# A change to a kernel

A Trainium2 kernel in raw Bass. Each change is traced through the code before it is run; then its result is given, and at the end why.

## The inputs

The reference program's inputs, by name, type and shape:

~~~text
L0_attn_x: float32 [4, 1024, 1024]
L0_attn_Wq: float32 [1024, 1024]
L0_attn_Wv: float32 [1024, 1024]
L0_attn_Wg: float32 [1024, 1024]
L0_attn_Wo: float32 [1024, 1024]
L0_attn_beta: float32 [16]
L0_attn_ln_g: float32 [1024]
L0_attn_ln_b: float32 [1024]
L0_ffn_router_w: float32 [64, 1024]
L0_ffn_w1: float32 [64, 384, 1024]
L0_ffn_v1: float32 [64, 384, 1024]
L0_ffn_w2: float32 [64, 384, 1024]
~~~

## The kernel

This version passes the check below. Parts that the changes do not touch are left out, as marked.

~~~python
from contextlib import ExitStack
import numpy as np
import concourse.bass as bass
from concourse import mybir
F32 = mybir.dt.float32
F32R = mybir.dt.float32r
I32 = mybir.dt.int32
ALU = mybir.AluOpType
ACT = mybir.ActivationFunctionType
AX_X = mybir.AxisListType.X
P = 128
TB = 512
NT = TB // P
SLOTS = 128
TOPK = 8
SEL = 64
EPB = 10
EARLY = 3
PIECES = 6
NEG = -3.0e38
EPS = 1e-5
def build(nc, x, proj_w, ew, router, lam_in, g_in, b_in, out, batches, seq, experts):
    D = x.shape[1]
    KC = D // P
    FF = ew.shape[3] * 4 // (KC * 2)
    FC = FF // P
    NTOK = batches * seq
    NB = NTOK // TB
    assert seq == 2 * TB and KC == 8 and experts == (NB - 2) * EPB + EARLY + 1 and experts <= SEL
    PW = ew.shape[3]
    PK = KC // 4
    assert PW == PK * 2 * FF == FC * (D // 2)
    XW = D + SEL
    HT = 2 * TB * batches
    NPJ = 4 * KC
    RN = 1.0 / D
    ctx = ExitStack()
    with ctx:
        sem_of = {}
        def sem(name):
            sem_of[name] = ctx.enter_context(nc.semaphore(name))
            return sem_of[name]
        top = [0]
        slab_bytes = 212640
        slab = ctx.enter_context(nc.sbuf_tensor("slab", [P, slab_bytes // 4], F32))
        slab_at = nc.sbuf_base - slab_bytes
        def place(name, shape, dt, at=None):
            size = int(np.prod(shape[1:])) * 4
            if at is None:
                at = top[0]
                top[0] += size
            assert at + size <= slab_bytes, (name, at, size)
            t = nc.alloc_sbuf_tensor_at(name, shape, dt, offset=slab_at + at, align_bytes=4)
            return t
# ... lines 55 to 70 left out
        xT_hi = place("xT_hi", [P, KC, TB], F32R)
        xT_lo = place("xT_lo", [P, KC, TB], F32R)
# ... lines 73 to 78 left out
        pw_raw = place("pw_raw", [P, 2, KC, P], F32)
        pw_hi = place("pw_hi", [P, 2, KC, P], F32R)
        pw_lo = place("pw_lo", [P, 2, KC, P], F32R)
        rt_both = place("rt_both", [P, 2, 2, KC, P], F32R)
        pw2_hi, pw2_lo = rt_both[:, 0, :, :, :], rt_both[:, 1, :, :, :]
        rt_hi, rt_lo = pw2_hi, pw2_lo
# ... lines 85 to 95 left out
        xraw = place("xraw", [P, 2, KC, P], F32, at_o)
# ... lines 97 to 143 left out
        psX = ctx.enter_context(nc.psum_tensor("psX", [P, 2, TB], F32))
        psH = ctx.enter_context(nc.psum_tensor("psH", [P, 2, TB], F32))
        psY = ctx.enter_context(nc.psum_tensor("psY", [P, 2, TB], F32))
        psA = ctx.enter_context(nc.psum_tensor("psA", [P, 2, TB], F32))
        chunks = lambda ps: ps[:, :, :].rearrange("p a (b c) -> p (a b) c", c=P)
        scratch = nc.dram_tensor("xn_scratch", (NTOK + P, XW), F32).ap()
        turned = nc.dram_tensor("xn_turned", (NTOK // P + 1, P, D), F32).ap()
        unused = nc.dram_tensor("unused", (2, P, 4), F32).ap()
# ... lines 152 to 170 left out
        s_phi, s_plo = sem("s_phi"), sem("s_plo")
# ... lines 172 to 187 left out
        s_pwhi, s_pwlo = sem("s_pwhi"), sem("s_pwlo")
# ... lines 189 to 228 left out
        N_PAR = 3
        NTILE = NTOK // P
        TKS = 6
        CS = 7
        def n1(j, mm, a):
            return NPJ * j + 4 * mm + a
        def half1(j, mm, a):
            return (NPJ // 2) * j + 2 * mm + a // 2
        def ng(j, m):
            return NPJ * j + 2 * KC + m
        def halfg(j, m):
            return (NPJ // 2) * j + KC + m // 2
        def n2(j, mm, w):
            return NPJ * j + 3 * KC + 2 * mm + w
        def half2(j, mm):
            return (NPJ // 2) * j + 3 * KC // 2 + mm
        def first_expert(j):
            return EPB * (j - 2) + EARLY
        def phases(eng, block):
            with eng.Fori(2, NB - 1) as j:
                block(j, first_expert(j), False)
            block(NB - 1, first_expert(NB - 1), True)
        def each_vq(eng, body):
            with eng.Fori(0, KC // 2) as mm:
                body(mm)
        def each_out(last, body):
            for i in range(KC // 2):
                body(i, not last or i < KC // 2 - 1)
        def tiles_under(p):
            k = 4 + 5 * (p // 4) + p % 4
            return ((), (k,)) if p % 4 < 3 else ((k,), (k + 1,))
        def group_of(k):
            return k // 2 if k < 2 * NT else k // NT + 2
        def tiles_of(g):
            return range(2 * g, 2 * g + 2) if g < 4 else range(NT * (g - 2), NT * (g - 1))
        def out_room(mm):
            return ((pw3_hi, pw3_lo), (pw_hi, pw_lo), (pw2_hi, pw2_lo), (pw3_hi, pw3_lo))[mm]
        def bank_out(j, i):
            return psH if isinstance(j, int) and j == 0 and i % 2 == 1 else psA
        def bank_of(k):
            return psA if k == 2 else psY if k == 3 else psX if k % 2 == 0 or k >= NTILE - KC else psH
        LISTED = 2 * (SLOTS // 8) - 1
        ROUNDS_OUT = (0, 1, 1, 2)
        ROUNDS_VQ = (3, 3, 3, 3)
        MERGE_G = (3, 3, 3, 3, 3, 1, 0, 0)
        def wait_alone(eng, semaphore, value):
            eng.wait_ge(semaphore, value)
            eng.sem_inc(s_passed, 1)
        block = ctx.enter_context(nc.Block())
        @block.sync
        def _(sp):
            def load_x(k):
                sp.dma_start(xt[:, k % 8, :], x[bass.ds(k * P, P), :]).then_inc(s_xld[k % 8], 16)
            def load_proj(j, r, known=False):
                if not known:
                    sp.wait_ge(s_pwlo, NPJ * j + r - 1)
                sp.dma_start(pw_raw[:, r % 2, :, :].rearrange("p k c -> p (k c)"),
                             proj_w[r, :, :]).then_inc(s_pw[r % 2], 16)
            def copy_x(i):
                sp.dma_start(out[bass.ds(i * P, P), :], x[bass.ds(i * P, P), :]
                             ).then_inc(s_x0 if i < NT else s_x1, 16)
            def store_w(q):
                wait_alone(sp, s_wm, q + 1)
                for s in range(NT):
                    sp.dma_start(scratch[bass.ds((NT * q + s) * P, P), D:XW],
                                 wt[:, q % 2, s, :]).then_inc(s_wst, 16)
            def router_step(k):
                if k > NT:
                    wait_alone(sp, s_praw, k - NT)
                    sp.dma_start(turned[k - 1, :, :], xraw[:, (k - 1) % 2, :, :].rearrange("p k c -> p (k c)")
                                 ).then_inc(s_tst[(k - 1) % 2], 16)
                if k + 1 < NTILE:
                    wait_alone(sp, s_xn, k + 2)
                    sp.dma_start(scratch[bass.ds((k + 1) * P, P), 0:D], xt[:, (k + 1) % 8, :]
                                 ).then_inc(s_xst[(k + 1) % 8], 16)
                if 8 <= k + 7 < NTILE:
                    sp.wait_ge(s_xst[(k - 1) % 8], 16 * ((k - 1) // 8 + 1))
                    wait_alone(sp, s_pT, k)
                    load_x(k + 7)
                if k % NT == 0 and k >= 2 * NT:
                    store_w(k // NT - 2)
            def load_piece(e, c, n_prev=None):
                if n_prev is not None:
                    sp.wait_ge(s_ewlo, n_prev)
                sp.dma_start(ew_raw[:, c % 3, :], ew[e, c, :, :]).then_inc(s_ew[c % 3], 16)
            def load_xn(tile):
                sp.dma_start(xn[:, :, :].rearrange("p k c -> p (k c)"),
                             turned[bass.ds(tile, 1), :, :].rearrange("a p c -> p (a c)")).then_inc(s_xnl, 16)
            def load_rest(e, cs=range(3)):
                for c in cs:
                    load_piece(e, 3 + c, PIECES * e + 1 + c)
            def load_first(e, cs=range(3)):
                for c in cs:
                    load_piece(e, c, PIECES * e - 2 + c)
            def next_xn(j, mm):
                sp.wait_ge(s_xlo, 4 * j + mm + 1)
                load_xn((j + 1) * NT + mm + 1)
# ... lines 326 to 408 left out
            def run(j, e0, last):
                def vq(mm):
                    for a in range(2, 6):
                        if a == 4:
                            load_rest(e0 + mm + 1)
                        sp.wait_ge(s_pwlo, n1(j, mm, a) + 1)
                        sp.dma_start(pw_raw[:, a % 2, :, :].rearrange("p k c -> p (k c)"),
                                     proj_w[4 * mm + a + 2, :, :]).then_inc(s_pw[a % 2], 16)
                    load_first(e0 + mm + 2)
                each_vq(sp, vq)
                for m in range(2, KC + 2):
                    sp.wait_ge(s_pwlo, ng(j, m) + 1)
                    sp.dma_start(pw_raw[:, m % 2, :, :].rearrange("p k c -> p (k c)"),
                                 proj_w[2 * KC + m + 2, :, :]).then_inc(s_pw[m % 2], 16)
# ... lines 423 to 430 left out
                def load_out(i):
                    sp.wait_ge(s_pwlo, NPJ * j + 3 * KC + i - 1)
                    sp.dma_start(pw_raw[:, i % 2, :, :].rearrange("p k c -> p (k c)"),
                                 proj_w[3 * KC + i, :, :]).then_inc(s_pw[i % 2], 16)
                load_out(4)
# ... lines 436 to 450 left out
                        load_out(11)
                    if more:
                        load_first(e0 + 8 + i)
                each_out(last, outp)
            phases(sp, run)
        @block.gpsimd
        def _(pool):
            pool.sem_inc(s_sum, 1)
            pool.memset(ident[:, :], 0.0).then_inc(s_const, 1)
            pool.wait_ge(s_const, 1)
            pool.affine_select(out=ident[:, :], in_=ident[:, :], compare_op=ALU.not_equal, fill=1.0, base=0,
                               pattern=[[-1, P]], channel_multiplier=1).then_inc(s_const, 1)
            def inv_std(g):
                pool.wait_ge(s_bn, 3 * g + 3)
                q, c = tiles_of(g)[0] // NT, slice(tiles_of(g)[0] % NT, tiles_of(g)[-1] % NT + 1)
                n = len(tiles_of(g))
                pool.tensor_tensor(rs[:, q % 2, c], ve[:, q % 2, c], half[:, 0:n], ALU.pow).then_inc(s_rs, 1)
            pool.wait_ge(s_vconst, 1)
            inv_std(0)
            inv_std(1)
            pool.wait_ge(s_nm, 2)
            for n in range(2):
                pool.wait_ge(s_pw[n], 16)
                pool.tensor_copy(pw_hi[:, n, :, :], pw_raw[:, n, :, :]).then_inc(s_pwhi, 1)
            inv_std(2)
            pool.memset(wt[:, :, :, :], 0.0)
            pool.memset(tok6[:, :, :], 0.0)
            pool.memset(mk[:, :, :], 0.0)
            pool.memset(ln6[:, :, :], 0.0).then_inc(s_clear, 1)
            inv_std(3)
            for h in range(2):
                pool.wait_ge(s_const, h + 2)
                pool.iota(key_iota[h * SEL:(h + 1) * SEL, :], pattern=[[-1, HT // 2]],
                          base=HT - h * (HT // 2), channel_multiplier=0).then_inc(s_const, 1)
            pool.wait_ge(s_const, 4)
            pool.dma_start(unused[0, :, :], half[:, :]).then_inc(s_sc, 16)
            pool.dma_start(unused[1, :, :], half[:, :]).then_inc(s_acc, 16)
            pool.wait_ge(s_acc, 16)
            pool.dma_start(unused[1, :, :], half[:, :]).then_inc(s_acc, 16)
            def gather(e):
                pool.tensor_copy(g_idx[:, :], idx[:, bass.ds(e, 1)]).then_inc(s_gi, 1)
                wait_alone(pool, s_gi, e + 1)
                pool.indirect_dma_start(xg[:, :], None, scratch,
                                        bass.IndirectOffsetOnAxis(ap=g_idx[:, 0:1], axis=0)
                                        ).then_inc(s_g, 16)
            def gather_next(e):
                pool.wait_ge(s_gT, e + 1)
                pool.wait_ge(s_w, e + 1)
                gather(e + 1)
            def scatter(e, adds):
                wait_alone(pool, s_sc, 16 * (e + 1))
                wait_alone(pool, s_acc, 16 * (adds + 2))
                pool.tensor_copy(s_idx[:, :], idx[:, bass.ds(e, 1)]).then_inc(s_sci, 1)
                pool.wait_ge(s_sci, e + 1)
                wait_alone(pool, s_ys, e + 1)
                pool.indirect_dma_start(out, bass.IndirectOffsetOnAxis(ap=s_idx[:, 0:1], axis=0),
                                        ys[:, :], None, compute_op=ALU.add).then_inc(s_sc, 16)
            def add_sums(j, mm, h):
                i = KC * j + 2 * mm + h
                pool.wait_ge(s_sq, i + 1)
                pool.wait_ge(s_sum, i + 1)
                pool.tensor_tensor(y_sum[:, :], y_sum[:, :], yb[:, 2 * mm + h, :], ALU.add)
                pool.tensor_tensor(q_sum[:, :], q_sum[:, :], sq[:, :], ALU.add).then_inc(s_sum, 1)
            def clear_sums(j):
                pool.memset(y_sum[:, :], 0.0)
                pool.memset(q_sum[:, :], 0.0).then_inc(s_sum0, 1)
                wait_alone(pool, s_sum0, j + 1)
            def weights_lo(n, slot, hi, lo):
                pool.wait_ge(s_pwhi, n + 1)
                pool.wait_ge(s_pwlo, n)
                pool.tensor_tensor(lo[:, slot, :, :], pw_raw[:, slot, :, :], hi[:, slot, :, :].bitcast(F32),
                                   ALU.subtract).then_inc(s_pwlo, 1)
            def inv_std_y(j):
                pool.wait_ge(s_col, CS * j + 4)
                pool.tensor_tensor(col[:, 4, :], col[:, 3, :], half[:, 0:NT], ALU.pow).then_inc(s_rsy, 1)
            def z_lo_of(j, m):
                pool.wait_ge(s_zhi, KC * j + m + 1)
                pool.tensor_tensor(z_lo[:, m, :], yb[:, m, :], z_hi[:, m, :].bitcast(F32),
                                   ALU.subtract).then_inc(s_zlo, 1)
            def add_out(j, mm):
                wait_alone(pool, s_go, 16 * j + 8 + 2 * mm + 2 + 2)
                h, u = mm // 2, mm % 2
                pool.dma_start(out[bass.ds(j * TB + u * 2 * P, 2 * P), h * TB:(h + 1) * TB]
                               .rearrange("(t p) c -> p t c", p=P), ot[:, u * 2:u * 2 + 2, :],
                               accum_op=ALU.add).then_inc(s_acc, 16)
            clear_sums(0)
            for p in range(2 * KC):
                mm = p // 4
                for k in tiles_under(p)[0] + tiles_under(p)[1]:
                    if k % NT == 2:
                        inv_std(group_of(k) + 1)
                if p % 4 == 0 and p > 0:
                    add_sums(0, mm - 1, 1)
                elif p % 4 == 2:
                    add_sums(0, mm, 0)
            add_sums(0, KC // 2 - 1, 1)
            inv_std_y(0)
            inv_std(NB + 1)
            for m in range(KC - 1):
                z_lo_of(0, m)
            pool.wait_ge(s_x0, 16 * NT)
            for mm in range(KC // 2):
                wait_alone(pool, s_acc, 16 * (mm + 2))
                add_out(0, mm)
                if mm == 0:
                    for w in range(2):
                        weights_lo(n2(0, 2, w), w, *out_room(2))
            wait_alone(pool, s_smm, 1)
            clear_sums(1)
            for mm in range(KC // 2):
                for h in range(2):
                    weights_lo(n1(1, mm, 2 + 2 * h), 0, pw_hi, pw_lo)
                    add_sums(1, mm, h)
            inv_std_y(1)
            for m in range(KC - 1):
                z_lo_of(1, m)
                if m == 4:
                    pool.wait_ge(s_ix, 5)
                    pool.wait_ge(s_wst, 16 * NTILE)
                    for u in range(8):
                        pool.wait_ge(s_xst[u], 16 * (NTILE // 8))
                    pool.wait_ge(s_spare, 48)
                    gather(0)
            pool.wait_ge(s_x1, 16 * (NTILE - NT))
            for mm in range(KC // 2):
                if mm == 0:
                    wait_alone(pool, s_acc, 16 * (KC // 2 + 2))
                else:
                    scatter(mm - 1, KC // 2 + mm)
                    gather_next(mm)
# ... lines 581 to 587 left out
                def vq(mm):
                    add_sums(j, mm, 0)
                    scatter(e0 + mm, 4 * j)
                    gather_next(e0 + mm + 1)
                    add_sums(j, mm, 1)
# ... lines 593 to 601 left out
                def outp(mm, more):
                    scatter(e0 + 6 + mm, 4 * j + mm)
                    if more:
                        gather_next(e0 + 7 + mm)
                    wait_alone(pool, s_sc, 16 * (e0 + 6 + mm + 2))
                    add_out(j, mm)
# ... lines 608 to 612 left out
        def _(act):
            act.sem_inc(s_go, 2)
            def normalize(k):
                act.wait_ge(s_nm, group_of(k) + 1)
                c = slice(k % NT, k % NT + 1)
                act.activation(xt[:, k % 8, :], xt[:, k % 8, :], ACT.Identity, bias=nmr[:, k // NT % 2, c],
                               scale=rs[:, k // NT % 2, c]).then_inc(s_xn, 1)
            def turned_hi(k):
                act.wait_ge(s_pT, k + 1)
                dst = xT_hi[:, :, k * P:(k + 1) * P] if k < NT else rt_hi[:, k % 2, :, :]
                if k >= NT:
                    if k >= NT + 2:
                        wait_alone(act, s_tst[k % 2], 16 * ((k - NT) // 2))
                    act.activation(xraw[:, k % 2, :, :], chunks(bank_of(k)), ACT.Copy).then_inc(s_praw, 1)
                act.activation(dst, chunks(bank_of(k)), ACT.Copy).then_inc(s_phi, 1)
            def exp_of(q):
                act.wait_ge(s_shf, q + 1)
                act.activation(ex[:, :, :], shf[:, :, :], ACT.Exp).then_inc(s_ex, 1)
            def logits_four():
                act.wait_ge(s_ls, 1)
                act.activation(s_sb[:, :], psY[:, 1, :], ACT.Copy).then_inc(s_lc, 1)
            def logits_parts(k):
                act.wait_ge(s_ls, k - NT + 2)
                act.activation(s_sb[:, 0:2 * P], psY[:, 0, 2 * P:4 * P], ACT.Copy).then_inc(s_lc, 1)
            def logits_out(q):
                act.wait_ge(s_rt, q + 1)
                if q > 0:
                    act.wait_ge(s_tk, TKS * (q - 1) + 2)
                act.activation(lg[:, :, :].rearrange("p s e -> p (s e)"), psY[:, 0, 0:NT * SEL],
                               ACT.Copy).then_inc(s_lgl, 1)
            def router_step(k):
                if k % NT == 2 and k > 2 * NT or k == NT + 3:
                    exp_of(k // NT - 1)
                turned_hi(k)
                if k + 1 < NTILE:
                    normalize(k + 1)
                if k == NT:
                    logits_four()
                else:
                    logits_parts(k - 1)
                if k % NT == 1 and k > NT:
                    logits_out(k // NT - 1)
            def proj_hi(n, slot, hf, used, dst=pw_hi):
                act.wait_ge(s_pw[slot], 16 * (hf + 1))
                if used is not None:
                    act.wait_ge(s_pj, used)
                act.activation(dst[:, slot, :, :], pw_raw[:, slot, :, :], ACT.Copy).then_inc(s_pwhi, 1)
            def piece_hi(e, c, used=True):
                act.wait_ge(s_ew[c % 3], 16 * (2 * e + c // 3 + 1))
                if used:
                    act.wait_ge(s_ewu, PIECES * e + c - 2)
                act.activation(ew_hi[:, c % 3, :], ew_raw[:, c % 3, :], ACT.Copy).then_inc(s_ewhi, 1)
            def silu_h(e):
                act.wait_ge(s_ewu, PIECES * e + 4)
                act.activation(sh[:, :], psH[:, 0, 0:FF], ACT.Silu).then_inc(s_si, 1)
            def hT_hi_of(e):
                act.wait_ge(s_hT, e + 1)
                act.activation(hT_hi[:, :, :].rearrange("p f c -> p (f c)"), psX[:, 0, 0:FF],
                               ACT.Copy).then_inc(s_hhi, 1)
            def y_out(e, part=None):
                if part != 1:
                    act.wait_ge(s_w, e + 1)
                    wait_alone(act, s_sc, 16 * (e + 1))
                for h in range(2) if part is None else (part,):
                    wait_alone(act, s_ewu, PIECES * e + 5 + h)
                    o = act.activation(ys[:, h * TB:(h + 1) * TB], psY[:, h, :], ACT.Copy,
                                       scale=w_tab[:, bass.ds(e, 1)])
                if part != 0:
                    o.then_inc(s_ys, 1)
            def gT_hi_of(e):
                wait_alone(act, s_g, 16 * (e + 1))
                act.activation(w_tab[:, bass.ds(e, 1)], xg[:, bass.ds(e + D, 1)], ACT.Copy).then_inc(s_w, 1)
                act.wait_ge(s_gT, e + 1)
                act.activation(gT_hi[:, :, :], chunks(psX), ACT.Copy).then_inc(s_ghi, 1)
            def hidden_part(e, c0=3):
                for c in range(c0, PIECES):
                    piece_hi(e, c)
                silu_h(e)
            def square(j, mm, h):
                act.wait_ge(s_vq, 16 * j + 4 * mm + 2 * h + 4)
                act.wait_ge(s_sum, KC * j + 2 * mm + h + 1)
                act.activation(sq[:, :], yb[:, 2 * mm + h, :], ACT.Square).then_inc(s_sq, 1)
            def gate(j, m):
                act.wait_ge(s_pj, ng(j, m) + 1)
                act.activation(gb[:, m, :], psA[:, m % 2, :], ACT.Silu).then_inc(s_go, 1)
            def rows6(j):
                act.wait_ge(s_tT, j + 1)
                act.activation(tok6T[:, :], psH[:, 1, :], ACT.Copy).then_inc(s_t6, 1)
            def z_hi_of(j, m):
                act.wait_ge(s_z, KC * j + m + 1)
                act.activation(z_hi[:, m, :], yb[:, m, :], ACT.Copy).then_inc(s_zhi, 1)
            def out_copy(j, i):
                act.wait_ge(s_pj, n2(j, i, 1) + 1)
                wait_alone(act, s_acc, 16 * (4 * j + i + 1))
                for t in range(2):
                    s = i % 2 * 2 + t
                    act.activation(ot[:, s, :], bank_out(j, i)[:, t, :], ACT.Copy,
                                   scale=col[:, 4, s:s + 1]).then_inc(s_go, 1)
            def proj_next(j, r):
                proj_hi(None, r % 2, (NPJ * j + r) // 2, NPJ * j + r - 1)
            def ahead(j, r, dst):
                proj_hi(None, r % 2, (NPJ * j + r) // 2, None, dst)
            normalize(0)
# ... lines 716 to 725 left out
            for p in range(2 * KC):
# ... lines 727 to 735 left out
                if p == 1:
                    act.wait_ge(s_lnT, 1)
                    act.activation(ln6T[:, :, :], chunks(psX), ACT.Copy).then_inc(s_l6, 1)
            square(0, KC // 2 - 1, 1)
            for m in range(KC):
# ... lines 741 to 757 left out
            def out_weights(mm):
                for w in range(2):
                    r = 3 * KC + 2 * mm + w
                    if mm == 2:
                        act.wait_ge(s_ls, NTILE - NT + 1)
                    proj_hi(None, w, r // 2, ng(0, KC - 2 + w) + 1 if mm == 1 else None if mm == 2 else
                            n2(0, 1, 0) + 1, out_room(mm)[0])
            def take_xT(j, mm):
                act.wait_ge(s_xnl, 16 * (4 * j + mm + 1))
                act.activation(xT_hi[:, :, bass.ds(mm * P, P)], xn[:, :, :], ACT.Copy).then_inc(s_xhi, 1)
            for u in range(2):
                act.wait_ge(s_tst[u], 16 * (NTILE - NT) // 2)
# ... lines 770 to 844 left out
            def run(j, e0, last):
                def vq(mm):
                    e = e0 + mm
                    S = lambda a: proj_hi(None, a % 2, half1(j, mm, a), n1(j, mm, a) - 1)
# ... lines 849 to 863 left out
                G = lambda m: proj_hi(None, m % 2, halfg(j, m), ng(j, m) - 1)
# ... lines 865 to 916 left out
        def _(dve):
            dve.sem_inc(s_vq, 2)
            dve.memset(half[:, :], -0.5).then_inc(s_vconst, 1)
            def stats_tile(k):
                dve.wait_ge(s_xld[k % 8], 16 * (k // 8 + 1))
                for i in range(2):
                    o = dve.bn_stats(bn[:, k // NT % 2, k % NT, i, :], xt[:, k % 8, i * TB:(i + 1) * TB])
                if k == tiles_of(group_of(k))[-1]:
                    o.then_inc(s_bn, 1)
            def stats_of(g):
                wait_alone(dve, s_bn, 3 * g + 1)
                h, c = tiles_of(g)[0] // NT % 2, slice(tiles_of(g)[0] % NT, tiles_of(g)[-1] % NT + 1)
                for k in tiles_of(g):
                    o = dve.bn_aggr(mv[:, h, k % NT, :], bn[:, h, k % NT, :, :].rearrange("p a b -> p (a b)"))
                o.then_inc(s_bn, 1)
                dve.wait_ge(s_bn, 3 * g + 2)
                dve.tensor_scalar(ve[:, h, c], mv[:, h, c, 1], EPS, None, ALU.add).then_inc(s_bn, 1)
            def shift_of(g):
                dve.wait_ge(s_rs, g + 1)
                h, c = tiles_of(g)[0] // NT % 2, slice(tiles_of(g)[0] % NT, tiles_of(g)[-1] % NT + 1)
                dve.scalar_tensor_tensor(nmr[:, h, c], mv[:, h, c, 0], -1.0, rs[:, h, c], ALU.mult,
                                         ALU.mult).then_inc(s_nm, 1)
            def low(k):
                dve.wait_ge(s_phi, k + 1)
                c = slice(k * P, (k + 1) * P)
                dst, hi = (xT_lo[:, :, c], xT_hi[:, :, c]) if k < NT else (rt_lo[:, k % 2, :, :],
                                                                         rt_hi[:, k % 2, :, :])
                raw = chunks(bank_of(k)) if k < NT else xraw[:, k % 2, :, :]
                dve.tensor_tensor(dst, raw, hi.bitcast(F32), ALU.subtract).then_inc(s_plo, 1)
            def top8_of(q):
                E = experts
                own = lambda i: dve.wait_ge(s_tk, TKS * q + i)
                dve.wait_ge(s_lgl, q + 1)
                for s in range(NT):
                    o = dve.max(m8[:, s, :], lg[:, s, 0:E])
                o.then_inc(s_tk, 1)
                own(1)
                dve.tensor_tensor(shf[:, :, :], lg[:, :, :], m8[:, :, 0:1].to_broadcast([P, NT, SEL]),
                                  ALU.subtract).then_inc(s_shf, 1)
                for s in range(NT):
                    o = dve.match_replace(rep[:, s, 0:E], m8[:, s, :], lg[:, s, 0:E], NEG)
                o.then_inc(s_tk, 1)
                own(2)
                dve.tensor_scalar(mk[:, :, q % 2 * SEL:q % 2 * SEL + E], rep[:, :, 0:E], NEG, None,
                                  ALU.is_equal).then_inc(s_tk, 1)
            def weights_of(q):
                E = experts
                own = lambda i: dve.wait_ge(s_tk, TKS * q + i)
                own(3)
                dve.wait_ge(s_ex, q + 1)
                w = wt[:, q % 2, :, 0:E]
                if q >= 2:
                    wait_alone(dve, s_wst, 16 * NT * (q - 1))
                dve.tensor_tensor(w, ex[:, :, 0:E], mk[:, :, q % 2 * SEL:q % 2 * SEL + E],
                                  ALU.mult).then_inc(s_tk, 1)
                own(4)
                dve.tensor_reduce(sm[:, 0, :], w, AX_X, ALU.add).then_inc(s_tk, 1)
                own(5)
                dve.reciprocal(sm[:, 1, :], sm[:, 0, :]).then_inc(s_tk, 1)
                own(6)
                dve.tensor_tensor(w, w, sm[:, 1, :].unsqueeze(2).to_broadcast([P, NT, E]),
                                  ALU.mult).then_inc(s_wm, 1)
            def keys_of(b):
                wait_alone(dve, s_mT, b + 1)
                view = lambda t: t[:, :].rearrange("p (s b) -> p s b", b=batches)[:, :, b:b + 1]
                dve.scalar_tensor_tensor(view(keys), psY[:, 1, :].unsqueeze(2), float(HT), view(key_base),
                                         ALU.mult, ALU.add).then_inc(s_key, 1)
            def router_step(k):
                if k % NT == NT - 1 and k + 1 < NTILE:
                    shift_of(group_of(k + 1))
                low(k)
                if k + 5 < NTILE:
                    stats_tile(k + 5)
                if k % NT == 2 and k + 2 < NTILE:
                    stats_of(group_of(k + 2))
                if k % (2 * NT) == NT and k > NT:
                    keys_of(k // (2 * NT) - 1)
                if k % NT == 1 and k > 2 * NT or k == NT + 2:
                    top8_of(k // NT - 1)
                if k % NT == 3 and k > NT:
                    weights_of(k // NT - 1)
            def eights(src, into, n, steps):
                c = slice(8 * n, 8 * n + 8)
                dve.max(into[:, c], src).then_inc(steps, 1)
                if n < SLOTS // 8 - 1:
                    dve.wait_ge(steps, 2 * n + 1)
                    dve.match_replace(src, into[:, c], src, -1.0).then_inc(steps, 1)
                    dve.wait_ge(steps, 2 * n + 2)
            def proj_lo(n, slot, dst=(pw_hi, pw_lo)):
                dve.wait_ge(s_pwhi, n + 1)
                dve.tensor_tensor(dst[1][:, slot, :, :], pw_raw[:, slot, :, :], dst[0][:, slot, :, :].bitcast(F32),
                                  ALU.subtract).then_inc(s_pwlo, 1)
            def piece_lo(e, c):
                dve.wait_ge(s_ewhi, PIECES * e + c + 1)
                dve.tensor_tensor(ew_lo[:, c % 3, :], ew_raw[:, c % 3, :], ew_hi[:, c % 3, :].bitcast(F32),
                                  ALU.subtract).then_inc(s_ewlo, 1)
            def hidden(e):
                dve.wait_ge(s_si, e + 1)
                dve.tensor_tensor(hh[:, :], psH[:, 1, 0:FF], sh[:, :], ALU.mult).then_inc(s_hh, 1)
            def hidden_part(e, c0=3):
                for c in range(c0, PIECES):
                    piece_lo(e, c)
                hidden(e)
            def hT_lo_of(e):
                dve.wait_ge(s_hhi, e + 1)
                dve.tensor_tensor(hT_lo[:, :, :].rearrange("p f c -> p (f c)"), psX[:, 0, 0:FF],
                                  hT_hi[:, :, :].rearrange("p f c -> p (f c)").bitcast(F32),
                                  ALU.subtract).then_inc(s_hlo, 1)
            def gT_lo_of(e):
                dve.wait_ge(s_ghi, e + 1)
                dve.tensor_tensor(gT_lo[:, :, :], chunks(psX), gT_hi[:, :, :].bitcast(F32),
                                  ALU.subtract).then_inc(s_glo, 1)
            def scan(j, mm, h):
                m = 2 * mm + h
                dve.wait_ge(s_car, KC * j + m + 1)
                dve.wait_ge(s_pj, n1(j, mm, 2 * h) + 1)
                dve.tensor_tensor_scan(st[:, :], lam[:, bass.ds(m, 1)].to_broadcast([P, TB]), psA[:, 0, :],
                                       start[:, bass.ds(m, 1)], ALU.mult, ALU.add).then_inc(s_vq, 1)
            def times_q(j, mm, h):
                m = 2 * mm + h
                dve.wait_ge(s_pj, n1(j, mm, 2 * h + 1) + 1)
                dve.wait_ge(s_vq, 16 * j + 4 * mm + 2 * h + 3)
                dve.tensor_tensor(yb[:, m, :], psA[:, 1, :], st[:, :], ALU.mult).then_inc(s_vq, 1)
                dve.tensor_copy(carry[:, bass.ds(m, 1)], st[:, TB - 1:TB]).then_inc(s_car, 1)
            def shift_in(j, m):
                dve.wait_ge(s_sh, KC * j + m + 1)
                ps = psH if isinstance(j, int) and j == 0 else psY
                dve.scalar_tensor_tensor(yb[:, m, :], yb[:, m, :], ln_g[:, m:m + 1], ps[:, m % 2, :],
                                         ALU.mult, ALU.add).then_inc(s_t, 1)
            def gate_in(j, m):
                dve.wait_ge(s_t, KC * j + m + 1)
                dve.wait_ge(s_go, 16 * j + m + 3)
                dve.tensor_tensor(yb[:, m, :], yb[:, m, :], gb[:, m, :], ALU.mult).then_inc(s_z, 1)
            def token_var(j):
                own = lambda i: dve.wait_ge(s_col, CS * j + i)
                dve.wait_ge(s_smm, j + 1)
                dve.tensor_scalar(col[:, 0:2, :], psH[:, 0, 0:2 * NT].rearrange("p (i t) -> p i t", t=NT),
                                  RN, None, ALU.mult).then_inc(s_col, 1)
                own(1)
                dve.tensor_tensor(col[:, 2, :], col[:, 0, :], col[:, 0, :], ALU.mult).then_inc(s_col, 1)
                own(2)
                dve.tensor_tensor(col[:, 2, :], col[:, 1, :], col[:, 2, :], ALU.subtract).then_inc(s_col, 1)
                own(3)
                dve.tensor_scalar(col[:, 3, :], col[:, 2, :], 0.0, EPS, ALU.max, ALU.add).then_inc(s_col, 1)
            def token_six(j):
                own = lambda i: dve.wait_ge(s_col, CS * j + i)
                dve.wait_ge(s_rsy, j + 1)
                dve.tensor_tensor(col[:, 1, :], col[:, 3, :], col[:, 4, :], ALU.mult).then_inc(s_col, 1)
                own(5)
                dve.tensor_copy(col_hi[:, :, :], col[:, 0:2, :]).then_inc(s_col, 1)
                own(6)
                six = tok6[:, :, 0:6].rearrange("p t (i r) -> p i t r", r=3)
                hi = col_hi[:, :, :].bitcast(F32)
                for r in range(2):
                    dve.tensor_copy(six[:, :, :, r], hi)
                dve.tensor_tensor(six[:, :, :, 2], col[:, 0:2, :], hi, ALU.subtract).then_inc(s_col, 1)
            def lo_z7(j):
                dve.wait_ge(s_zhi, KC * (j + 1))
                dve.tensor_tensor(z_lo[:, KC - 1, :], yb[:, KC - 1, :], z_hi[:, KC - 1, :].bitcast(F32),
                                  ALU.subtract).then_inc(s_zlo7, 1)
            def starts(j):
                dve.wait_ge(s_car, KC * j + 1)
                dve.tensor_scalar(start[:, :], carry[:, :], keep[:, bass.ds(j, 1)], None,
                                  ALU.mult).then_inc(s_st0, 1)
                wait_alone(dve, s_st0, j + 1)
            def xT_lo_of(j, mm):
                dve.wait_ge(s_xhi, 4 * j + mm + 1)
                c = bass.ds(mm * P, P)
                dve.tensor_tensor(xT_lo[:, :, c], xn[:, :, :], xT_hi[:, :, c].bitcast(F32),
                                  ALU.subtract).then_inc(s_xlo, 1)
            def gain_rows():
                dve.wait_ge(s_clear, 1)
# ... lines 1089 to 1092 left out
                dve.tensor_copy(ln2_hi[:, :, :], ln2[:, :, :]).then_inc(s_ln, 1)
                dve.wait_ge(s_ln, 2)
                six = ln6[:, :, 0:6].rearrange("p k (i r) -> p i k r", r=3)
                hi = ln2_hi[:, :, :].bitcast(F32)
                for r in (0, 2):
                    dve.tensor_copy(six[:, :, :, r], hi)
                dve.tensor_tensor(six[:, :, :, 1], ln2[:, :, :], hi, ALU.subtract).then_inc(s_ln, 1)
            stats_tile(0)
            stats_tile(1)
            stats_of(0)
            stats_tile(2)
            shift_of(0)
            stats_tile(3)
            stats_of(1)
            dve.memset(carry[:, :], 0.0).then_inc(s_car, 1)
            dve.memset(idx[:, :], 0)
            dve.memset(ones[:, :], 1.0)
            dve.wait_ge(s_const, 2)
            dve.tensor_tensor(fold[:, :], ident[:, 0:SEL], ident[:, SEL:P], ALU.add)
            shift_of(1)
            for b in range(NB):
                o = dve.memset(keep[:, b:b + 1], float(b % 2))
            o.then_inc(s_vconst, 1)
            stats_tile(4)
            proj_lo(0, 0)
            for k in range(NT):
                low(k)
            stats_tile(5)
            stats_of(2)
            proj_lo(1, 1)
            shift_of(2)
            dve.wait_ge(s_rhi, 1)
            dve.tensor_tensor(r_hl[:, :, SEL:2 * SEL], r_raw[:, :, :], r_hl[:, :, 0:SEL].bitcast(F32),
                              ALU.subtract).then_inc(s_rlo, 1)
            stats_tile(6)
            stats_tile(7)
            stats_of(3)
            dve.wait_ge(s_vconst, 2)
            starts(0)
            dve.wait_ge(s_lam, 1)
            for p in range(2 * KC):
                mm, a = p // 4, p % 4
                for k in tiles_under(p)[0]:
                    router_step(k)
                if a % 2 == 0:
                    scan(0, mm, a // 2)
                else:
                    times_q(0, mm, a // 2)
                proj_lo(p + 2, p % 2)
                if p == 0:
                    gain_rows()
                    shift_of(3)
                    stats_tile(8)
                for k in tiles_under(p)[1]:
                    router_step(k)
                if p == 2:
                    dve.wait_ge(s_const, 4)
                    dve.tensor_copy(key_base[:, :], key_iota[:, :]).then_inc(s_vconst, 1)
                    dve.wait_ge(s_vconst, 3)
            for m in range(KC):
                if m < KC - 2:
                    proj_lo(ng(0, m + 2), m % 2)
                elif m == KC - 2:
                    for w in range(2):
                        proj_lo(n2(0, 0, w), w, (pw3_hi, pw3_lo))
                if m == 0:
                    token_var(0)
                    router_step(NTILE - KC)
                    token_six(0)
                if m in (1, 2):
                    router_step(NTILE - KC + m)
                if m == 2:
                    shift_in(0, 0)
# ... lines 1166 to 1175 left out
                if m > 2:
                    router_step(NTILE - KC + m)
            lo_z7(0)
            def list8(r):
                eights(keys[:, :], l1, r, s_ext)
            def merge8(r):
                eights(l2[:, :], lf, r, s_mrg)
            done = 0
            for mm in range(KC // 2):
                if mm == 1:
                    dve.wait_ge(s_key, NB // 2 - 1)
                    keys_of(NB // 2 - 1)
                    dve.wait_ge(s_key, NB // 2)
                if mm in (0, 2):
                    for w in range(2):
# ... lines 1191 to 1196 left out
                elif mm == 1:
                    dve.wait_ge(s_pwlo, n2(0, 3, 0))
                    for w in range(2):
                        proj_lo(n2(0, 3, w), w, out_room(3))
# ... lines 1201 to 1204 left out
            for mm in range(KC // 2):
                scan(1, mm, 0)
                list8(done)
                times_q(1, mm, 0)
                dve.wait_ge(s_pwlo, n1(1, mm, 3))
                proj_lo(n1(1, mm, 3), 1)
                list8(done + 1)
# ... lines 1212 to 1214 left out
                times_q(1, mm, 1)
                dve.wait_ge(s_pwlo, n1(1, mm, 5))
                proj_lo(n1(1, mm, 5), 1)
                done += ROUNDS_VQ[mm]
# ... lines 1219 to 1295 left out
            def run(j, e0, last):
                starts(j)
                def vq(mm):
                    e = e0 + mm
                    S = lambda a: proj_lo(n1(j, mm, a), a % 2)
# ... lines 1301 to 1315 left out
                G = lambda m: proj_lo(ng(j, m), m % 2)
# ... lines 1317 to 1367 left out
        def _(pe):
            def three(dst, l_hi, l_lo, r_hi_, r_lo_, first, last):
                pe.matmul(dst, l_hi, r_hi_, start=first, stop=False)
                pe.matmul(dst, l_hi, r_lo_, start=False, stop=False)
                return pe.matmul(dst, l_lo, r_hi_, start=False, stop=last)
            pe.wait_ge(s_const, 2)
            def turn_tile(k):
                pe.wait_ge(s_xn, k + 1)
                if k >= NTILE - KC:
                    pe.wait_ge(s_phi, k)
                    pe.wait_ge(s_plo, k - 1)
                elif k >= NT:
                    pe.wait_ge(s_plo, k - 1)
                for c in range(KC):
                    o = pe.transpose(bank_of(k)[:, c // 4, (c % 4) * P:(c % 4 + 1) * P],
                                     xt[:, k % 8, c * P:(c + 1) * P], ident[:, :])
                o.then_inc(s_pT, 1)
            def logits_first():
                pe.wait_ge(s_plo, NT)
                pe.wait_ge(s_rlo, 1)
                for c in range(KC):
                    for i in range(2):
                        o = pe.matmul(psY[:, 1, :], r_hl[:, c, :], (xT_hi, xT_lo)[i][:, c, :],
                                      start=c == 0 and i == 0, stop=c == KC - 1 and i == 1)
                o.then_inc(s_ls, 1)
            def logits(k):
                pe.wait_ge(s_plo, k + 1)
                for c in range(KC):
                    o = pe.matmul(psY[:, 0, 2 * P:4 * P].rearrange("p (a b) -> p a b", b=P), r_hl[:, c, :],
                                  rt_both[:, :, k % 2, c, :], start=c == 0, stop=c == KC - 1)
                o.then_inc(s_ls, 1)
            def fold_first():
                pe.wait_ge(s_lc, 1)
                for s in range(NT):
                    o = pe.matmul(psY[:, 0, s * SEL:(s + 1) * SEL], s_sb[:, s * P:(s + 1) * P], fold[:, :],
                                  start=True, stop=True)
                o.then_inc(s_rt, 1)
            def fold_parts(k):
                q, s = k // NT, k % NT
                pe.wait_ge(s_lc, k - NT + 2)
                if s == 0:
                    pe.wait_ge(s_lgl, q)
                for i in range(2):
                    o = pe.matmul(psY[:, 0, s * SEL:(s + 1) * SEL], s_sb[:, i * P:(i + 1) * P], fold[:, :],
                                  start=i == 0, stop=i == 1)
                if s == NT - 1:
                    o.then_inc(s_rt, 1)
            def masks_turn(b):
                pe.wait_ge(s_tk, TKS * (2 * b + 1) + 3)
                if b > 0:
                    pe.wait_ge(s_key, b)
                for s in range(NT):
                    o = pe.transpose(psY[:, 1, s * P:(s + 1) * P], mk[:, s, :], ident[:, :])
                o.then_inc(s_mT, 1)
            def router_step(k):
                if k == NT + 1:
                    fold_first()
                elif k > NT + 1:
                    fold_parts(k - 2)
                if k < NTILE:
                    turn_tile(k)
                if k == NT:
                    logits_first()
                else:
                    logits(k - 1)
                if k % (2 * NT) == 3 and k > 2 * NT:
                    masks_turn(k // (2 * NT) - 1)
            def proj(n, bank, slot, hi, lo, inside=()):
                pe.wait_ge(s_pwlo, n + 1)
                for k in range(KC):
                    if k == KC // 2:
                        for i in inside:
                            router_step(i)
                    o = three(psA[:, bank, :], pw_hi[:, slot, k, :], pw_lo[:, slot, k, :], hi[:, k, :],
                              lo[:, k, :], k == 0, k == KC - 1)
                o.then_inc(s_pj, 1)
            def vq_proj(j, mm, a, inside=()):
                pe.wait_ge(s_vq, 16 * j + 4 * mm + a + 1)
                if a < 2:
                    pe.wait_ge(s_go, 16 * j + a + 1)
                proj(n1(j, mm, a), a % 2, a % 2, xT_hi, xT_lo, inside)
            def g_proj(j, m):
                if m < 2:
                    pe.wait_ge(s_vq, 16 * j + 17 + m)
                else:
                    pe.wait_ge(s_go, 16 * j + m + 1)
                proj(ng(j, m), m % 2, m % 2, xT_hi, xT_lo)
            def out_pass(j, h, u, pieces):
                for q in pieces:
# ... lines 1457 to 1459 left out
                    if u == 0:
                        pe.wait_ge(s_zlo, (KC - 1) * j + min(2 * q + 2, KC - 1))
                        if q == 3:
                            pe.wait_ge(s_zlo7, j + 1)
                        pe.wait_ge(s_pwlo, NPJ * j + 3 * KC + 4 * h + q + 1)
                    if isinstance(j, int) and j == 0:
                        room = out_room(2 * h + q // 2)
# ... lines 1467 to 1478 left out
            def gather_turn(e):
                pe.wait_ge(s_g, 16 * (e + 1))
                for k in range(KC):
                    o = pe.transpose(psX[:, k // 4, (k % 4) * P:(k % 4 + 1) * P], xg[:, k * P:(k + 1) * P],
                                     ident[:, :])
                o.then_inc(s_gT, 1)
            def hidden_mm(e, parts=range(4)):
                for c in parts:
                    if c == 0:
                        pe.wait_ge(s_glo, e + 1)
                    pe.wait_ge(s_ewlo, PIECES * e + c + 1)
                    for kk in range(PK):
                        k = PK * c + kk
                        for w in range(2):
                            cols = slice((2 * kk + w) * FF, (2 * kk + w + 1) * FF)
                            o = three(psH[:, w, 0:FF], gT_hi[:, k, :], gT_lo[:, k, :], ew_hi[:, c % 3, cols],
                                      ew_lo[:, c % 3, cols], k == 0, k == KC - 1)
                    o.then_inc(s_ewu, 1)
            def hidden_turn(e):
                pe.wait_ge(s_hh, e + 1)
                for f in range(FC):
                    o = pe.transpose(psX[:, 0, f * P:(f + 1) * P], hh[:, f * P:(f + 1) * P], ident[:, :])
                o.then_inc(s_hT, 1)
            def output_mm(e, halves=range(2)):
                for h in halves:
                    if h == 0:
                        pe.wait_ge(s_hlo, e + 1)
                    c = 4 + h
                    pe.wait_ge(s_ewlo, PIECES * e + c + 1)
                    for f in range(FC):
                        cols = slice(f * TB, (f + 1) * TB)
                        o = three(psY[:, h, :], hT_hi[:, f, :], hT_lo[:, f, :], ew_hi[:, c % 3, cols],
                                  ew_lo[:, c % 3, cols], f == 0, f == FC - 1)
                    o.then_inc(s_ewu, 1)
            def token_sums(j):
                pe.wait_ge(s_sum, KC * (j + 1) + 1)
                for i, t in enumerate((y_sum, q_sum)):
                    for s in range(NT):
                        o = pe.matmul(psH[:, 0, i * NT + s:i * NT + s + 1], t[:, s * P:(s + 1) * P],
                                      ones[:, 0:1], start=True, stop=True)
                o.then_inc(s_smm, 1)
            def token_turn(j):
                pe.wait_ge(s_col, CS * j + 7)
                for t in range(NT):
                    o = pe.transpose(psH[:, 1, t * P:(t + 1) * P], tok6[:, t, :], ident[:, :])
                o.then_inc(s_tT, 1)
            def shift(j, m):
                if m > 1:
                    pe.wait_ge(s_t, KC * j + m - 1)
                ps = psH if isinstance(j, int) and j == 0 else psY
                pe.matmul(ps[:, m % 2, :], ln6T[:, m, :], tok6T[:, :], start=True, stop=True
                          ).then_inc(s_sh, 1)
            for k in range(NT):
                turn_tile(k)
            pe.wait_ge(s_pwlo, 1)
            for c in range(2):
                pe.wait_ge(s_plo, 3 + c)
                cols = slice(c * 2 * P, (c + 1) * 2 * P)
                for k in range(KC):
# ... lines 1538 to 1543 left out
            for p in range(2 * KC):
# ... lines 1545 to 1550 left out
                if p == 1:
                    pe.wait_ge(s_ln, 3)
                    pe.wait_ge(s_plo, NT + 1)
                    for k in range(KC):
                        o = pe.transpose(psX[:, k // 4, (k % 4) * P:(k % 4 + 1) * P], ln6[:, k, :], ident[:, :])
                    o.then_inc(s_lnT, 1)
            for m in range(KC):
                g_proj(0, m)
                if m == 0:
                    pe.wait_ge(s_plo, NTILE - KC)
                    token_sums(0)
                elif m > 2:
# ... lines 1563 to 1606 left out
            def run_out(j, e, h, u):
                out_pass(j, h, u, range(2))
                hidden_turn(e)
                out_pass(j, h, u, (2,))
                output_mm(e)
                gather_turn(e + 1)
                out_pass(j, h, u, (3,))
                hidden_mm(e + 1)
# ... lines 1615 to 1618 left out
                def vq(mm):
                    e = e0 + mm
                    vq_proj(j, mm, 0)
                    vq_proj(j, mm, 1)
                    hidden_turn(e)
                    vq_proj(j, mm, 2)
                    output_mm(e)
                    gather_turn(e + 1)
                    vq_proj(j, mm, 3)
                    hidden_mm(e + 1)
# ... lines 1629 to 1667 left out
def kernel(L0_attn_x, L0_attn_Wq, L0_attn_Wv, L0_attn_Wg, L0_attn_Wo, L0_attn_beta, L0_attn_ln_g,
# ... lines 1669 to 1671 left out
    B, S, D = L0_attn_x.shape
    E, F, _ = L0_ffn_w1.shape
    K, H = D // P, L0_attn_beta.shape[0]
    NB = B * S // TB
    cut = lambda w: np.asarray(w).reshape(K, P, K, P).transpose(2, 1, 0, 3)
# ... lines 1677 to 1693 left out
    aps = {n: nc.dram_tensor(n + "_dram", a.shape, F32, kind="ExternalInput").ap() for n, a in arrays.items()}
    out = nc.dram_tensor("out_dram", (B * S, D), F32, kind="ExternalOutput").ap()
# ... lines 1696 to 1700 left out
~~~

## The check

Each version is built for the chip and then run in the instruction-level simulator with its race detector on. The run must end, and the outputs must be finite and agree with the reference within bounds. A version can fail by a data race, a semaphore race, a deadlock, NaN or inf, wrong values, a read of memory that it has not written, or a refusal by the build. The simulator fills memory that was never written with NaN and refuses most reads of bytes that still belong to an earlier tile.

## Change 1, to the kernel above

~~~diff
--- before.py
+++ after.py
@@ -533,21 +533,33 @@
                 pool.dma_start(out[bass.ds(j * TB + u * 2 * P, 2 * P), h * TB:(h + 1) * TB]
                                .rearrange("(t p) c -> p t c", p=P), ot[:, u * 2:u * 2 + 2, :],
                                accum_op=ALU.add).then_inc(s_acc, 16)
+            def turned_lo(k):
+                pool.wait_ge(s_phi, k + 1)
+                pool.tensor_tensor(rt_lo[:, k % 2, :, :], xraw[:, k % 2, :, :], rt_hi[:, k % 2, :, :].bitcast(F32),
+                                   ALU.subtract).then_inc(s_plo, 1)
+            def router_step(k):
+                turned_lo(k)
+                if k % NT == 2:
+                    inv_std(group_of(k) + 1)
             clear_sums(0)
             for p in range(2 * KC):
                 mm = p // 4
-                for k in tiles_under(p)[0] + tiles_under(p)[1]:
-                    if k % NT == 2:
-                        inv_std(group_of(k) + 1)
+                for k in tiles_under(p)[0]:
+                    router_step(k)
                 if p % 4 == 0 and p > 0:
                     add_sums(0, mm - 1, 1)
                 elif p % 4 == 2:
                     add_sums(0, mm, 0)
+                for k in tiles_under(p)[1]:
+                    router_step(k)
             add_sums(0, KC // 2 - 1, 1)
             inv_std_y(0)
-            inv_std(NB + 1)
-            for m in range(KC - 1):
-                z_lo_of(0, m)
+            for m in range(KC):
+                router_step(NTILE - KC + m)
+                if m == 2:
+                    z_lo_of(0, 0)
+                if m >= 2:
+                    z_lo_of(0, m - 1)
             pool.wait_ge(s_x0, 16 * NT)
             for mm in range(KC // 2):
                 wait_alone(pool, s_acc, 16 * (mm + 2))
@@ -939,10 +951,8 @@
             def low(k):
                 dve.wait_ge(s_phi, k + 1)
                 c = slice(k * P, (k + 1) * P)
-                dst, hi = (xT_lo[:, :, c], xT_hi[:, :, c]) if k < NT else (rt_lo[:, k % 2, :, :],
-                                                                         rt_hi[:, k % 2, :, :])
-                raw = chunks(bank_of(k)) if k < NT else xraw[:, k % 2, :, :]
-                dve.tensor_tensor(dst, raw, hi.bitcast(F32), ALU.subtract).then_inc(s_plo, 1)
+                dve.tensor_tensor(xT_lo[:, :, c], chunks(bank_of(k)), xT_hi[:, :, c].bitcast(F32),
+                                  ALU.subtract).then_inc(s_plo, 1)
             def top8_of(q):
                 E = experts
                 own = lambda i: dve.wait_ge(s_tk, TKS * q + i)
@@ -984,7 +994,6 @@
             def router_step(k):
                 if k % NT == NT - 1 and k + 1 < NTILE:
                     shift_of(group_of(k + 1))
-                low(k)
                 if k + 5 < NTILE:
                     stats_tile(k + 5)
                 if k % NT == 2 and k + 2 < NTILE:
~~~

### Trace

**Step 1. The diff, hunk by hunk.**
- Hunk 1a, gpsimd: new `turned_lo(k)` waits on `s_phi`, reads `xraw[:, k % 2]` and `rt_hi`, writes `rt_lo`, increments `s_plo`. New `router_step(k)` calls it and, at `k % NT == 2`, `inv_std(group_of(k) + 1)`.
- Hunk 1b: in the p loop, tiles of `tiles_under(p)[0]` go before `add_sums` and those of `[1]` after it.
- Hunk 1c: `inv_std(NB + 1)` and the plain `z_lo_of` loop are replaced by a loop over m in 0..7 of `router_step(NTILE - KC + m)` with `z_lo_of` interleaved.
- Hunk 2, vector: `low(k)` keeps only the form for k < NT (`xT_lo`, PSUM source).
- Hunk 3: vector `router_step` loses `low(k)`, and with it the wait `s_phi >= k + 1`.

**Step 2. Are the operands legal on GpSimd?** The Trainium skill's PSUM page says GpSimd cannot touch PSUM. `turned_lo` reads `xraw` and `rt_hi` and writes `rt_lo`, all placed in SBUF. The F32R output matches the form of `weights_lo`, which has an F32R destination and a bitcast of hi. Shapes are [P, KC, P] on all three. Legal.

**Step 3. Two engines now increment `s_plo`. Can a wait be met by the wrong increments?** Vector gives increments 1 to 4, GpSimd 5 to 32. The first GpSimd increment needs `s_phi >= 5`, hence `turn_tile(4)` on the tensor queue. Before the p loop that queue executes `pe.wait_ge(s_plo, 3 + c)` for c = 0, 1, so it has seen 4 before any step of tile 4. All four vector increments have landed by then. Later increments come from one queue, in order of k. Closed.

**Step 4. Reuse of `xraw` and `rt_both`.** For k = 6, ACT writes `xraw[:, 0]` after `s_pT >= 7`. `turn_tile(6)` waited `s_plo >= 5`, so `turned_lo(4)`, which read slot 0, is complete. The store of that slot is covered by `s_tst`. For `rt_lo` slot 0, `turned_lo(6)` needs `s_phi >= 7`, hence `turn_tile(6)`. On the tensor queue this follows `logits(4)` or the first logits in issue order, and the Trainium skill's TensorE page states that matmuls start and complete in program order. A middle tile, k = 14, gives the same with `s_plo >= 13`. At the end, k = 31 needs `s_plo >= 30` for `turn_tile(31)`. The reuse is ordered.

**Step 5. What did the removed `s_phi` wait protect on vector?**
- `shf` is rewritten by `top8_of(q)` after `weights_of(q-1)` waited `s_ex >= q`.
- `mk` half 0 is rewritten by `top8_of(2)` at k = 13, after `keys_of(0)` at k = 12 waited `s_mT >= 1`.
- `nmr` is rewritten by `shift_of(g)` after `s_rs >= g + 1`; GpSimd now reaches that `inv_std` behind `s_phi >= k + 1`, past the old ACT readers.
- `ve` reuse follows the `s_rs` wait of the group two earlier; `mv` is read by vector alone, and its reuse follows the `s_bn` wait at the head of `stats_of`.

None of these needs the removed wait.

**Step 6. Does the interleaving in the p loop form a cycle?** At p = 2, GpSimd runs `add_sums(0, 0, 0)` and then `router_step(6)`. The square needs `s_vq >= 4`, from vector's p = 1. If ACT handles tile 6 first, that needs `s_plo >= 5` and, for `logits(5)`, `s_plo >= 6`; both were given at p = 0 and 1. `inv_std(group_of(6) + 1)` is `inv_std(4)` and waits `s_bn >= 15`, which vector's `stats_of(4)` gives at its own step 6. Vector's step 7 then needs `s_rs >= 5`.

At p = 8, `add_sums(0, 1, 1)` needs p = 7's product and tile 14 follows it; `logits(13)` needs `s_plo >= 14`, already given. At p = 15 the tiles are 22 and 23: `inv_std(8)` waits `s_bn >= 27`, given by `stats_of(8)` at k = 22. ACT's printed helpers suffice here, though its p-loop body is partly left out. No cycle shows.

**Step 7. The tail loop, by hand.** The assertions give `experts == (NB - 2) * 10 + 4 <= 64`, so NB is at most 8. With NB = 8, NTILE = 32 and m = 0..7 gives k = 24..31.
- m = 0, 1: `turned_lo(24)` and `turned_lo(25)`.
- m = 2: `turned_lo(26)`; 26 % 4 == 2, `group_of(26)` = 8, so `inv_std(9)`, which is the old `inv_std(NB + 1)`. Then `z_lo_of` 0 and 1.
- m = 3, 4, 5: tiles 27, 28, 29 and `z_lo_of` 2, 3, 4. `s_zlo` stands at 5.
- m = 6: `turned_lo(30)`; 30 % 4 == 2 again, and `group_of(30)` = 30 // 4 + 2 = 9, so `inv_std(10)` is called.

Does group 10 exist? The old code never made this call: its loop ended at tile 23 and one explicit `inv_std(NB + 1)` followed.

**Step 8. The value that `inv_std(10)` waits for.** It begins with `pool.wait_ge(s_bn, 3 * g + 3)`, which is 33. Each group gives three increments: one in `stats_tile` at the group's last tile and two in `stats_of`. Vector calls `stats_of(group_of(k + 2))` only under `k % NT == 2 and k + 2 < NTILE`. At k = 26 it is `stats_of(9)`, reaching 30. At k = 30 the test 32 < 32 is false. `stats_tile(k + 5)` is likewise guarded by `k + 5 < NTILE`, so no tile 32 is measured. The total over groups 0..9 is 30, and 33 is not reached. The new GpSimd `router_step` has no `k + 2 < NTILE` guard. The mismatch does not depend on NB, since k = NTILE - 2 always has remainder 2.

**Step 9. Does anything later release it?** All printed increments of `s_bn` are in `stats_tile` and `stats_of`, which serve input tiles below NTILE. GpSimd stops in order, so `turned_lo(31)` and `z_lo_of(0, 5)` are never issued. `s_plo` ends at 31, and `logits(31)` waits for 32. `s_zlo` ends at 5, while `out_pass` for u == 0, q == 2 waits for min(6, 7) = 6. The tensor queue therefore stops as well. Part of `out_pass` is left out, but its printed wait is enough.

**Step 10. Weighing.** Buffer reuse, the split `s_plo` count and engine legality close on quoted waits. The extra `inv_std(10)` waits for `s_bn >= 33` where only 30 increments exist, on every schedule and before any output projection. The forecast is a hang of the GpSimd queue at tile 30, with the tensor engine stuck behind it.

Verdict before the run: it deadlocks (chance of passing: 3 in 100).

### Result

The version deadlocked.

~~~text
DeadlockException: Deadlock detected!
simulate(): machine quiescent with 37 timeline(s) still parked — deadlock:
  core 0 I-1606: parked on SemWait { wait: SyncWait { sync_type: semaphore, id: 128, ant_name: Some("s_bn"), wait_mode: sem_ge_imm, wait_value: Some(33), wait_reg: None }, receive_overhead_ns: 35 }
  core 0 I-2890: parked on SemWait { wait: SyncWait { sync_type: semaphore, id: 139, ant_name: Some("s_ls"), wait_mode: sem_ge_imm, wait_value: Some(29), wait_reg: None }, receive_overhead_ns: 8 }
  core 0 I-5185: parked on SemWait { wait: SyncWait { sync_type: semaphore, id: 141, ant_name: Some("s_lgl"), wait_mode: sem_ge_imm, wait_value: Some(8), wait_reg: None }, receive_overhead_ns: 7 }
[cut]
~~~

## Trying a fix

Steps 7 to 9 found it: the first parked wait, `s_bn` 33, is `inv_std(10)`, reached at tile 30, where `s_bn` ends at 30. The repair must skip that call while keeping `inv_std(9)` at tile 26, so the guard of vector's `stats_of` belongs in GpSimd's `router_step`.

~~~diff
--- before.py
+++ after.py
@@ -540,5 +540,5 @@
             def router_step(k):
                 turned_lo(k)
-                if k % NT == 2:
+                if k % NT == 2 and k + 2 < NTILE:
                     inv_std(group_of(k) + 1)
             clear_sums(0)
~~~

With NTILE at 32, the guard stops only the call at k = 30; tiles 6 to 26 still give groups 4 to 9, matching `stats_of`. GpSimd then reaches `turned_lo(31)`, so `s_plo` reaches 32 and `s_zlo` reaches 7. The run already passed `z_lo_of(0, 4)`, so the interleaving likely holds. The remaining risk is a later buffer race between `xraw` or `z_lo` and left-out lines, which the hang could have hidden. Passing is the likelier outcome. Chance of passing: 86 in 100.

The patched version passed the check.

The patched version passed the check, as forecast; it was not run on a chip. The run bears out that the extra `inv_std(10)` was the fault and that no second one lay behind it under this check. The guard cures it: `inv_std(9)` stays at tile 26, no order is added, and the whole move of the subtraction to GpSimd is kept.

## Why change 1 failed

A wait may ask only for a count that its producers reach. In its `router_step` the vector queue calls `stats_of` only under the test `k + 2 < NTILE`, so its last group is 9, and the calls of `inv_std` must end with that group. Before the change, the remainder test covered only tiles up to 23, and one explicit `inv_std(NB + 1)` asked for the last group.

By the code's arithmetic the wait cannot be met on a chip either. The Trainium skill's page on hangs names an unsatisfiable set of semaphore waits as a usual cause (not run).

The trace in hindsight. The forecast was right. Step 8 decided it, after step 7 had run the tail by hand. Step 9's ends also recount: `s_plo` is 4 + 27 = 31, and `s_zlo` is 5 against min(6, 7) = 6. Step 6 rested partly on the left-out ACT loop body, and step 9 on the printed part of `out_pass`. The first run reached tile 30 on the GpSimd queue, so no cycle in the p loop stopped it earlier. The patched version ran past tile 30 and passed, so the check found no race or cycle where steps 4 to 6 saw none.

To carry over. When a loop that holds a conditional wait is extended to new indices, evaluate the condition at every new index and compare each awaited count with the producer's total. Where the producer stops at a guard, here `k + 2 < NTILE`, the waits must stop with it, by the same guard or by the bounds of their own loop.
